# A change to a kernel

A Trainium2 kernel in raw Bass. Each change is traced through the code before it is run; then its result is given, and at the end why.

## The inputs

The reference program's inputs, by name, type and shape:

~~~text
x: float32 [2048, 256]
adj: float32 [2048, 2048]
L0_gnn_Wq: float32 [256, 2048]
L0_gnn_Wk: float32 [256, 2048]
L0_gnn_Wv: float32 [256, 2048]
L0_gnn_Wout: float32 [2048, 256]
L1_gnn_W1: float32 [256, 64]
L1_gnn_W2: float32 [64, 64]
L1_gnn_W3: float32 [256, 64]
L1_gnn_U1: float32 [2, 256, 256]
L1_gnn_U2: float32 [2, 256, 256]
L1_gnn_U3: float32 [2, 256, 256]
L1_gnn_gamma: float32 [256]
L1_gnn_beta: float32 [256]
L2_gnn_W: float32 [256, 256]
L2_gnn_b: float32 [256]
L3_gnn_weight: float32 [256, 256]
~~~

## The kernel

This version passes the check below. Parts that the changes do not touch are left out, as marked.

~~~python
from contextlib import ExitStack
import concourse.bass as bass
from concourse import mybir
F32 = mybir.dt.float32
F16 = mybir.dt.float16
BF16 = mybir.dt.bfloat16
I32 = mybir.dt.int32
U32 = mybir.dt.uint32
ALU = mybir.AluOpType
ACT = mybir.ActivationFunctionType
X = mybir.AxisListType.X
ABSMAX = bass.bass_isa.ReduceOp.absmax
ds = bass.ds
P = 128
N, D, HEADS = 2048, 256, 8
T = N // P
KC = D // P
CH = N // (N // HEADS)
ROWS = N // HEADS
BANK = 512
# ... lines 21 to 27 left out
A_SCALE = 64.0
X_SCALE = 1024.0
# ... lines 30 to 33 left out
L2_ROOM = 128.0
# ... lines 35 to 37 left out
class Chain:
    def __init__(self, engine, sem, base=0):
        self.engine, self.sem, self.base, self.n = engine, sem, base, 0
    def __call__(self, ins):
        self.note(ins)
        self.wait()
    def wait(self):
        self.engine.wait_ge(self.sem, self.base + self.n)
    def note(self, ins):
        self.n += 1
        ins.then_inc(self.sem, 1)
# ... lines 49 to 61 left out
def build(nc, a, out):
    g = ExitStack()
    def sb(stack, name, shape, dt=F32):
        return stack.enter_context(nc.sbuf_tensor(name, shape, dt))
    def ps(stack, name, shape, dt=F32):
        return stack.enter_context(nc.psum_tensor(name, shape, dt))
    with g:
        def phase(run, *args, **kwargs):
            own = []
            def sem(name):
                own.append(nc.alloc_semaphore(name))
                return own[-1]
            run(nc, sb, ps, sem, *args, **kwargs)
            nc.clear_and_free_semaphores(own)
            nc.all_engine_barrier()
        bias_d = nc.dram_tensor("bias_scratch", (T, P, N), F32, kind="Internal").ap()
        at_d = nc.dram_tensor("adjT_scratch", (T, P, 2 * N), F16, kind="Internal").ap()
        x_d = nc.dram_tensor("x_scratch", (P, T, D), F32, kind="Internal").ap()
        acc = sb(g, "acc", [P, T, D])
        ident = sb(g, "ident", [P, P])
        am = sb(g, "am", [P, 4])
        winv = sb(g, "winv", [P, 4])
        sc = sb(g, "sc", [P, 8])
# ... lines 85 to 90 stand in the diff
            hT_hi = sb(c, "hT_hi", [P, KC, N], F16)
# ... lines 92 to 110 stand in the diff
                QT, KT = sb(c1, "logit_q", [P, N]), sb(c1, "logit_k", [P, N])
# ... lines 112 to 118 stand in the diff
                phase(refresh, "u3", XA, XA, ident, halfp, weight=a["L1_gnn_U3"][1], onto=Y)
            AT = sb(c, "adjT", [P, T, 2, T, P], F16)
            W3, bb = sb(c, "l3_w", [P, KC, D]), sb(c, "l2_bias", [P, D])
            l2_out, l3_in, l3_out = sb(c, "l2_out", [P, 2, T]), sb(c, "l3_in", [P, T]), sb(c, "l3_out", [P, T])
            Hq = [sb(c, f"h_{n}", [P, T, D], F16) for n in ("hi", "lo")]
            phase(onward, a, Y, acc, x_d, at_d, AT, at_here, ident, halfp, gb, scales, wtop, W3, bb, l2_out, l3_in, l3_out, Hq)
            phase(last, AT, at_here, ident, ident16, halfp, W3, bb, acc, Y, Hq, l2_out, l3_in, l3_out, out)
        nc.clear_and_free_semaphores(at_here)
def setup(nc, sb, ps, sem, a, bias_d, acc, ident, am, winv, sc, halfp, WH, WL, hT_hi, hT_lo):
    w_loaded = [sem(f"{w}_loaded") for w in ("wq", "wk", "wv", "wout")]
    x_loaded, rest_loaded = sem("x_loaded"), sem("rest_loaded")
    dve, pool = sem("setup_dve"), sem("setup_pool")
    extremes, largest, powers, w_hi, stats_done = sem("extremes"), sem("largest"), sem("powers"), sem("w_hi"), sem("stats_done")
    rstd_done, centred, rectified, h_tp, h_hi, h_lo = (sem(s) for s in ("rstd_done", "centred", "rectified", "h_tp", "h_hi", "h_lo"))
    ident_made = sem("ident_made")
# ... lines 134 to 141 left out
        block = nc.Block()
        with block:
            @block.sync
            def _(sp):
                sp.dma_start(hx[:, :, :], a["x"].rearrange("(t p) d -> p t d", p=P)).then_inc(x_loaded, 16)
                for n, w in enumerate(("Wq", "Wk", "Wv")):
                    sp.dma_start(stage[n][:, :, :], a["L0_gnn_" + w].rearrange("(k p) n -> p k n", p=P)).then_inc(w_loaded[n], 16)
                sp.dma_start(wo[:, :, :], a["L0_gnn_Wout"].rearrange("(t p) d -> p t d", p=P)).then_inc(w_loaded[3], 16)
                sp.wait_ge(extremes, 1)
                for q in range(2):
                    sp.dma_start(acc[:, :, :].rearrange("p (c q) d -> p c q d", q=2)[:, :, q, :],
                                 nodes(a["x"])[:, :, q, :]).then_inc(rest_loaded, 16)
                sp.wait_ge(rest_loaded, 32)
# ... lines 155 to 204 left out
            def _(s):
                for t in range(T):
                    s.wait_ge(centred, t + 1)
                    nc.scalar.activation(hx[:, t, :], hx[:, t, :], ACT.Relu, scale=H_SCALE).then_inc(rectified, 1)
                s.wait_ge(powers, 1)
                for n in range(3):
                    nc.scalar.activation(WH[n][:, :, :], stage[n][:, :, :], ACT.Copy, scale=winv[:, n:n + 1]).then_inc(w_hi, 1)
                for b in range(2 * T // 4):
                    k, t0 = b % KC, b // KC * BANK
                    s.wait_ge(h_tp, b + 1)
                    nc.scalar.activation(hT_hi[:, k, t0:t0 + BANK], tp[b % 2][:, :], ACT.Copy).then_inc(h_hi, 1)
            @block.tensor
            def _(pe):
                pe.wait_ge(ident_made, 1)
                pe.wait_ge(rectified, T)
                for b in range(2 * T // 4):
                    k, t0 = b % KC, b // KC * 4
                    if b >= 2:
                        pe.wait_ge(h_lo, b - 1)
                    for t in range(4):
                        last = nc.tensor.transpose(tp[b % 2][:, t * P:(t + 1) * P], hx[:, t0 + t, k * P:(k + 1) * P], ident[:, :])
                    last.then_inc(h_tp, 1)
def adjacency(nc, sb, ps, sem, adj, bias_d, at_d, sc, ident, deg, row_mask):
    loaded = [sem(f"adj_loaded{u}") for u in range(4)]
    (copied, zeroed, made, dve, tposed, hi_done, lo_done, summed) = (
        sem("adj_" + s) for s in ("copied", "zeroed", "made", "dve", "tposed", "hi", "lo", "summed"))
    stored = [sem(f"bias_stored{q}") for q in range(2)]
    at_stored = [sem(f"at_stored{q}") for q in range(2)]
    rows = adj.rearrange("(q p c) m -> c q p m", q=2, p=P, c=CH)
    AHEAD = 4
    HALF = N // 2
    with ExitStack() as c:
        A = [sb(c, f"adj_rows{u}", [P, N]) for u in range(AHEAD)]
        W = [sb(c, f"adj_permuted{q}", [P, N]) for q in range(2)]
        E = sb(c, "adj_zero", [P, N])
# ... lines 240 to 245 left out
        block = nc.Block()
        with block:
            @block.sync
            def _(sp):
                def store(i, u):
                    n, q, turn = AHEAD * i + u, u % 2, 2 * i + u // 2
                    sp.wait_ge(made, n + 1 + FREE)
                    sp.dma_start(bias_d[ds(n, 1), :, :].rearrange("a p m -> p (a m)"), B[q][:, :]).then_inc(stored[q], 16)
                    sp.wait_ge(lo_done, 2 * n + 2 + 2 * FREE)
                    sp.dma_start(at_d[ds(n, 1), :, :].rearrange("a p m -> p (a m)"),
                                 AT[q][:, :, :, :].rearrange("p x m n -> p (x m n)")).then_inc(at_stored[q], 16)
                for u in range(AHEAD):
                    sp.dma_start(A[u][:, :], rows[u // 2, u % 2, :, :]).then_inc(loaded[u], 16)
                with sp.Fori(0, T // AHEAD) as i:
                    for u in range(AHEAD):
                        store(i, u)
                for q in range(2):
                    sp.wait_ge(stored[q], 16 * CH + 16)
                    sp.wait_ge(at_stored[q], 16 * CH + 16)
            @block.tensor
            def _(pe):
                with pe.Fori(0, T // AHEAD) as i:
                    for u in range(AHEAD):
                        n, q = AHEAD * i + u, u % 2
                        pe.wait_ge(loaded[u], 16 * i + 16)
                        rows_u = permuted(A[u][:, :])
                        for h in range(2):
                            pe.wait_ge(lo_done, 2 * n + h + 1)
                            for t in range(T // 2 * h, T // 2 * (h + 1)):
                                last = nc.tensor.transpose(TP[q][:, t * P:(t + 1) * P], rows_u[:, t // 2, t % 2 * P:(t % 2 + 1) * P], ident[:, :])
                            last.then_inc(tposed, 1)
# ... lines 277 to 299 left out
            def _(v):
# ... lines 301 to 309 left out
                with v.Fori(0, T // AHEAD) as i:
                    for u in range(AHEAD):
# ... lines 312 to 314 left out
                        nc.vector.tensor_scalar(E[:, :], W[q][:, :], 0.0, FAR, ALU.is_equal, ALU.mult).then_inc(zeroed, 1)
                        v.wait_ge(zeroed, n + 1)
                        v.wait_ge(stored[q], 16 * turn + 16)
                        nc.vector.scalar_tensor_tensor(out=B[q][:, :], in0=W[q][:, :], scalar=sc[:, 2:3], in1=E[:, :],
                                                       op0=ALU.mult, op1=ALU.add, accum_out=count[:, ds(n, 1)]).then_inc(made, 1)
# ... lines 320 to 326 left out
                link = Chain(v, dve)
                v.wait_ge(lo_done, 2 * T + 2 * FREE)
                nc.vector.tensor_reduce(deg[:, 1, :], col[:, :, :], X, ALU.add).then_inc(summed, 1)
                v.wait_ge(made, T + FREE)
                link(nc.vector.tensor_scalar(count[:, :], count[:, :], 1.0 / FAR, None, ALU.mult))
                link(nc.vector.scalar_tensor_tensor(out=row_mask[:, 1, 0:T], in0=count[:, :], scalar=0.5, in1=count[:, :],
                                                    op0=ALU.is_ge, op1=ALU.mult))
# ... lines 334 to 344 stand in the diff
    wo_rows = wout.rearrange("(h k p) d -> h p k d", k=KC, p=P)
    with ExitStack() as c:
        VT = [sb(c, f"vT_{n}", [P, KC, N], F16) for n in ("hi", "lo")]
        QT = [sb(c, f"qT_{n}", [P, KC, N], F16) for n in ("hi", "lo")]
        KT = [sb(c, f"kT_{n}", [P, KC, N], F16) for n in ("hi", "lo")]
        VW = [sb(c, f"vw_{n}", [P, T, D], F16) for n in ("hi", "lo")]
        WO = [sb(c, f"wo_{n}", [P, KC, D], F16) for n in ("hi", "lo")]
        wo_st = sb(c, "wo_stage", [P, KC, D])
        B = [sb(c, f"bias{n}", [P, N]) for n in range(2)]
        E = [sb(c, f"e{n}", [P, N]) for n in range(2)]
        EH, EL = (sb(c, f"e_{n}", [P, N], F16) for n in ("hi", "lo"))
# ... lines 356 to 361 stand in the diff
        bank = [L[b // 2][:, b % 2 * BANK:(b % 2 + 1) * BANK] for b in range(4)]
        kinds = [(1, KT), (0, QT), (2, VT), None]
        def m0(par): return small[:, par, 0:1]
        def m1(par): return small[:, par, 1:2]
        def nb(par): return small[:, par, 2:3]
        def ssum(par): return small[:, par, 3:4]
        def masked(par): return small[:, par, 4:5]
        def r(par): return small[:, par, 5:6]
        block = nc.Block()
        with block:
            @block.sync
            def _(sp):
                def bias(t, par):
                    sp.dma_start(B[par][:, :], bias_d[ds(t, 1), :, :].rearrange("a p m -> p (a m)")).then_inc(bias_par[par], 16)
                def turned(i, par):
                    sp.wait_ge(hi_s, i + 1)
                    sp.wait_ge(av_done, i - 1 + PT_FREE)
                    sp.sem_inc(ready, 1)
                    sp.dma_start_transpose(PT[par][0][:, :, :], EH[:, :]).then_inc(hi_turned, 16)
                    sp.wait_ge(lo_s, i + 1 + LO_FREE)
                    sp.sem_inc(ready, 1)
                    sp.dma_start_transpose(PT[par][1][:, :, :], EL[:, :]).then_inc(lo_turned, 16)
                def item(i, after, par):
                    sp.wait_ge(logits_read, 2 * i + 2 + READS_FREE)
                    bias(after, par)
                    turned(i, par)
                def items(h):
                    with sp.Fori(0, T // 2 - 1) as j:
                        for par in range(2):
# ... lines 391 to 406 stand in the diff
            def _(pe):
                def project(h, n):
                    kind = kinds[n]
# ... lines 410 to 437 left out
                def qk(i, t, first=None):
# ... lines 439 to 450 left out
                def av(i, par, h):
                    pe.wait_ge(vw_free, PER_VW * (h + 1) + VW_FREE)
                    pe.wait_ge(av_free, i + 1)
# ... lines 454 to 460 left out
                def items(h):
                    with pe.Fori(0, T // 2 - 1) as j:
                        for par in range(2):
                            t = 2 * j + par
                            qk(T * h + t + 2, t + 2)
# ... lines 466 to 471 stand in the diff
                with pe.Fori(0, HEADS - 1) as h:
                    items(h)
                    for n in range(3):
                        project(h + 1, n)
                    av(T * h + T - 2, 0, h)
                    qk(T * h + T, 0, h + 1)
                    av(T * h + T - 1, 1, h)
                    project(h + 1, 3)
                    qk(T * h + T + 1, 1)
                items(HEADS - 1)
                av(T * HEADS - 2, 0, HEADS - 1)
                av(T * HEADS - 1, 1, HEADS - 1)
            def batch(n, u, b):
                source = VP[b % 2][:, :] if kinds[n] is None else bank[b]
# ... lines 486 to 491 stand in the diff
                    s.wait_ge(maxed, i + 1)
                    nc.scalar.activation(masked(par), nb(par), ACT.Exp, bias=minus[:, 0:1], scale=1.0)
                    nc.scalar.activation(E[par][:, :], E[par][:, :], ACT.Exp, bias=nb(par), scale=sc[:, 0:1],
# ... lines 495 to 498 left out
                    nc.scalar.activation(EH[:, :], E[par][:, :], ACT.Copy, scale=P_SCALE).then_inc(hi_s, 1)
# ... lines 500 to 505 left out
                def begin(h):
                    s.wait_ge(wo_loaded, 16 * (h + 1))
                    nc.scalar.activation(WO[0][:, :, :], wo_st[:, :, :], ACT.Copy, scale=winv[:, 3:4]).then_inc(wo_hi_s, 1)
# ... lines 509 to 513 left out
                def items(h):
                    with s.Fori(0, T // 2 - 1) as j:
                        for par in range(2):
                            exp(T * h + 2 * j + par + 2, par)
# ... lines 518 to 523 left out
            def _(v):
                nc.vector.memset(minus[:, :], MASKED).then_inc(bank_free, BANKS_FREE)
                nc.vector.memset(small[:, :, :], 0.0).then_inc(wo_lo_s, 1)
                v.wait_ge(wo_lo_s, 1)
                v.wait_ge(bank_free, BANKS_FREE)
                nc.vector.memset(small[:, :, :], 0.0).then_inc(logits_read, READS_FREE)
                v.wait_ge(logits_read, READS_FREE)
                nc.vector.memset(small[:, :, :], 0.0).then_inc(vw_free, VW_FREE)
                v.wait_ge(vw_free, VW_FREE)
                nc.vector.memset(small[:, :, :], 0.0).then_inc(av_free, AV_FREE)
                v.wait_ge(av_free, AV_FREE)
                nc.vector.memset(small[:, :, :], 0.0).then_inc(av_done, PT_FREE)
# ... lines 536 to 541 stand in the diff
                def masks(t, par, link):
                    link.note(nc.vector.tensor_copy(small[:, par, 6:8], row_mask[:, :, ds(t, 1)].rearrange("p x a -> p (x a)")))
                def peak(i, t, par, half, link):
# ... lines 545 to 547 left out
                    link.note(nc.vector.tensor_copy(spare[:, half:half + 1], minus[:, :]))
# ... lines 549 to 552 left out
                def peaks(i, t, par, link):
# ... lines 554 to 557 left out
                    nc.vector.tensor_scalar(nb(par), m1(par), sc[:, 1:2], None, ALU.mult).then_inc(maxed, 1)
# ... lines 559 to 568 left out
                def add(i, t, par, link):
                    link.wait()
                    v.wait_ge(av_done, i + 1 + PT_FREE)
                    nc.vector.scalar_tensor_tensor(out=acc[:, ds(t, 1), :].rearrange("p a d -> p (a d)"), in0=AV[par][:, :], scalar=r(par),
                                                   in1=acc[:, ds(t, 1), :].rearrange("p a d -> p (a d)"),
                                                   op0=ALU.mult, op1=ALU.add).then_inc(av_free, 1)
# ... lines 575 to 579 left out
                            nc.vector.scalar_tensor_tensor(out=to[1], in0=source, scalar=VW_SCALE if n == 3 else 1.0, in1=to[0],
                                                           op0=ALU.mult, op1=ALU.subtract).then_inc(vw_free if n == 3 else bank_free, 1)
                def weights(h):
# ... lines 583 to 590 stand in the diff
                            i, t = T * h + 2 * j + par, 2 * j + par
                            lo(i + 1, 1 - par, link)
# ... lines 593 to 611 stand in the diff
                    evacuate(h + 1, 0)
                    lo(T * h + T - 1, 1, link)
# ... lines 614 to 618 left out
                    add(T * h + T - 1, T - 1, 1, link)
                    evacuate(h + 1, 3)
# ... lines 621 to 707 stand in the diff
    asked, powed, aimed, made, tp_s, xt_s, prod_s, cut_s, lo_s, dve = (
        sem("onw_" + s) for s in ("asked", "powed", "aimed", "made", "turned", "xT", "product", "cut", "lo", "dve"))
# ... lines 710 to 712 left out
    with ExitStack() as c:
        w2, wT = sb(c, "l2_w", [P, KC, D]), sb(c, "l2_wT", [P, KC, D])
        row, ones = sb(c, "l2_b_row", [1, D]), sb(c, "l2_ones", [1, P])
# ... lines 716 to 722 left out
        w_tp, bc = ps(c, "l2_tp", [P, BANK]), ps(c, "l2_bc", [P, D])
# ... lines 724 to 726 left out
        block = nc.Block()
        with block:
            @block.sync
            def _(sp):
                sp.dma_start(w2[:, :, :], a["L2_gnn_W"].rearrange("(k p) n -> p k n", p=P)).then_inc(w_loaded, 16)
                sp.dma_start(W3[:, :, :], a["L3_gnn_weight"].rearrange("(k p) n -> p k n", p=P)).then_inc(w_loaded, 16)
                sp.dma_start(row[:, :], a["L2_gnn_b"].rearrange("(a d) -> a d", a=1)).then_inc(w_loaded, 16)
                for b in range(QUADS):
                    sp.dma_start(add[:, QUAD * b:QUAD * (b + 1), :], shifted_d[:, QUAD * b:QUAD * (b + 1), :]).then_inc(x_here[b], 16)
                sp.wait_ge(w_loaded, 48)
                for b in range(QUADS):
                    sp.wait_ge(x_here[b], 16)
                for t in range(T):
                    sp.dma_start(AT[:, t, :, :, :].rearrange("p x m n -> p (x m n)"), at_d[t, :, :]).then_inc(at_here[t], 16)
            @block.gpsimd
            def _(pl):
                def power(n):
                    x, b = ASKS[n]
                    q = slice(QUAD * b, QUAD * (b + 1))
                    pl.wait_ge(asked, n + 1)
                    nc.gpsimd.tensor_tensor(rstd[:, x, q], rstd[:, x, q], halfp[:, q], ALU.pow).then_inc(powed, 1)
                for n in range(len(ASKS)):
                    power(n)
# ... lines 750 to 884 left out
def last(nc, sb, ps, sem, AT, at_here, ident, ident16, halfp, W3, bb, acc, spent, Hq, l2_out, l3_in, l3_out, out):
    biased, prod_s, added, asked, powed, aimed, made, tp_s, xt_s, u_s, hi_s, lo_s, sum_s, xs_s, final, stored, dve = (
# ... lines 887 to 891 left out
    with ExitStack() as c:
# ... lines 893 to 904 left out
        block = nc.Block()
        with block:
            @block.sync
            def _(sp):
                for t in range(T):
                    sp.wait_ge(final, t + 1)
                    sp.dma_start(nodes(out)[:, t // 2, t % 2, :], acc[:, t, :]).then_inc(stored, 16)
                sp.wait_ge(stored, 16 * T)
            @block.gpsimd
            def _(pl):
                def bias(tiles):
# ... lines 916 to 1007 left out
            def _(v):
# ... lines 1009 to 1019 left out
                def aim(b):
                    q = slice(QUAD * b, QUAD * (b + 1))
                    link.wait()
                    nc.vector.tensor_scalar(rstd[:, q], mv[:, q, 1], LN_EPS, None, ALU.add).then_inc(asked, 1)
                    v.wait_ge(powed, b + 1)
# ... lines 1025 to 1036 left out
                        remainder(t // QUAD - 1)
                remainder(QUADS - 1)
                for t in range(T):
# ... lines 1040 to 1049 stand in the diff
    with ExitStack() as c:
        if norm:
            stats, mv, rstd = sb(c, name + "_stats", [P, T, 6]), sb(c, name + "_mv", [P, T, 2]), sb(c, name + "_rstd", [P, T])
        if parts:
            rest = sb(c, name + "_rest", [P, T, D])
        if turn:
            xT = [sb(c, f"{name}_xT{n}", [P, KC, BANK]) for n in range(2)]
            TP = [[ps(c, f"{name}_tp{n}{k}", [P, BANK]) for k in range(KC)] for n in range(2)]
        if weight is not None:
            W = sb(c, name + "_w", [P, KC, D])
            U = [ps(c, f"{name}_u{n}", [P, BANK]) for n in range(2)]
        if logits is not None:
            w1, w2, w3, QT, KT = logits
            Q, K = ps(c, name + "_q", [64, BANK]), ps(c, name + "_k", [P, BANK])
# ... lines 1064 to 1069 stand in the diff
                    sp.dma_start(W[:, :, :], weight.rearrange("(k p) d -> p k d", p=P)).then_inc(w_loaded, 16)
            @block.gpsimd
            def _(pl):
                if norm:
                    pl.wait_ge(stats_done, 1)
                    nc.gpsimd.tensor_tensor(rstd[:, :], rstd[:, :], halfp[:, :], ALU.pow).then_inc(rstd_done, 1)
                if bias is not None:
                    for t in range(T):
                        pl.wait_ge(centred, t + 1)
                        nc.gpsimd.tensor_tensor(bias[0][:, t, :], bias[0][:, t, :], bias[1][:, :], ALU.add).then_inc(biased, 1)
            if turn:
                @block.tensor
                def _(pe):
                    def turned(b):
                        if norm:
                            pe.wait_ge(ready, QUAD * b + QUAD)
                        if b >= 2:
                            pe.wait_ge(xt_s, KC * (b - 1))
# ... lines 1088 to 1090 left out
                        last.then_inc(tp_s, 1)
                    def products(b):
                        pe.wait_ge(xt_s, KC * (b + 1))
                        x = xT[b % 2]
                        if weight is not None:
                            if b:
                                pe.wait_ge(u_read, QUAD * b)
# ... lines 1098 to 1101 left out
                        if logits is not None:
                            if b:
                                pe.wait_ge(q_read, 2 * b)
                            for o, w in ((Q, w1[:, :, :]), (K, w3x)):
                                for k in range(KC):
                                    last = nc.tensor.matmul(o[:, :], w[:, k, :], x[:, k, :], start=(k == 0), stop=(k == 1))
# ... lines 1108 to 1113 stand in the diff
                            products(b - 1)
                    products(QUADS - 1)
                    if logits is not None:
                        pe.wait_ge(q_read, 2 * QUADS)
                        for b in range(QUADS):
                            nc.tensor.matmul(TP[b // 2][b % 2][:, :], w2x, QT[0:64, b * BANK:(b + 1) * BANK],
                                             start=True, stop=True).then_inc(w2_s, 1)
            @block.scalar
            def _(s):
                for b in range(QUADS + 2):
                    if norm and b < QUADS:
                        for t in range(QUAD * b, QUAD * b + QUAD):
                            s.wait_ge(centred, t + 1)
                            nc.scalar.activation(dst[:, t, :], dst[:, t, :], ACT.Relu).then_inc(ready, 1)
                    if turn and 1 <= b <= QUADS:
                        s.wait_ge(tp_s, b)
                        if b >= 3:
                            s.wait_ge(prod_s, b - 2)
# ... lines 1132 to 1142 left out
            def _(v):
                link = Chain(v, dve)
                def read(b):
# ... lines 1146 to 1153 left out
                    if logits is not None:
                        nc.vector.tensor_copy(QT[0:64, b * BANK:(b + 1) * BANK], Q[:, :]).then_inc(q_read, 1)
                        nc.vector.tensor_copy(in_order(KT[:, :])[:, QUAD // 2 * b:QUAD // 2 * (b + 1), :, :],
                                              K[:, :].rearrange("d (c q p) -> d c q p", q=2, p=P)).then_inc(q_read, 1)
                def cut(b):
                    tiles = range(QUAD * b, QUAD * b + QUAD)
                    v.wait_ge(scaled, QUAD * b + QUAD)
                    for t in tiles:
                        link.note(nc.vector.tensor_copy(parts[0][:, t, :], rest[:, t, :]))
                    link.wait()
# ... lines 1164 to 1166 left out
                    if lo_gain is not None:
                        link.wait()
                        for t in tiles:
                            link.note(nc.vector.tensor_scalar(parts[1][:, t, :], rest[:, t, :], lo_gain, None, ALU.mult))
                if norm:
                    normalize_stats(nc, v, link, src, stats, mv)
                    nc.vector.tensor_scalar(rstd[:, :], mv[:, :, 1], LN_EPS, None, ALU.add).then_inc(stats_done, 1)
                    v.wait_ge(rstd_done, 1)
# ... lines 1175 to 1180 stand in the diff
                    if parts and b:
                        cut(b - 1)
                if parts:
                    cut(QUADS - 1)
                if logits is not None:
                    for b in range(QUADS):
                        v.wait_ge(w2_s, b + 1)
                        nc.vector.tensor_copy(QT[:, b * BANK:(b + 1) * BANK], TP[b // 2][b % 2][:, :]).then_inc(w2_read, 1)
def nucleus(nc, sb, ps, sem, name, QT, KT, parts, out, ident, diffusion):
    weights, at_d, scales, ident16, y, sc, Xp, Xf, Xb, step = diffusion
    jobs = [(Xp, 2)] if step == 0 else [(Xf, 1), (Xb, 1)]
    (u_loaded, hi_loaded, lo_loaded, s_prod, rsc_s, xs_s, parts_s, rest_cut, s_tp, s_xt, weighted, y_s) = (
        sem(f"{name}_{s}") for s in ("u_loaded", "at_hi", "at_lo", "s_product", "row_scales", "xs", "xs_hi", "xs_lo", "xs_turned",
                                     "xs_T", "weighted", "y"))
    (scores, peaked, exped, masked_s, rs_s, tp_s, hi_s, rest_s, lo_s, prod_s, out_s, minus_made) = (
        sem(f"{name}_{s}") for s in ("scores", "peaked", "exped", "masked", "kept_inverse", "turned", "hi", "rest", "lo", "product",
                                     "out", "minus_made"))
    (asked, flagged, pchain) = (sem(f"{name}_{s}") for s in ("asked", "flagged", "pool_chain"))
# ... lines 1199 to 1202 left out
    with ExitStack() as c:
# ... lines 1204 to 1212 left out
        small = sb(c, name + "_small", [P, 12, G])
        top, kept = sb(c, name + "_top", [P, G, 8]), sb(c, name + "_kept", [P, G, 8])
# ... lines 1215 to 1239 left out
        SP = L[1][:, 3 * BANK:4 * BANK]
# ... lines 1241 to 1245 left out
        block = nc.Block()
        with block:
            @block.sync
            def _(sp):
                for n, u in enumerate(weights):
                    sp.dma_start(U[:, n, :, :], u.rearrange("(k p) d -> p k d", p=P)).then_inc(u_loaded, 16)
                for t in range(T):
                    if t:
                        sp.wait_ge(s_prod, len(jobs) * t)
                    sp.dma_start(AH[:, :, :].rearrange("p m n -> p (m n)"), at_d[t, :, 0:N]).then_inc(hi_loaded, 16)
                    sp.dma_start(AL[:, :, :].rearrange("p m n -> p (m n)"), at_d[t, :, N:2 * N]).then_inc(lo_loaded, 16)
            @block.tensor
            def _(pe):
# ... lines 1259 to 1290 left out
                def logits(g, k):
# ... lines 1292 to 1498 left out
            def _(pl):
                link = Chain(pl, pchain)
                def spread(n):
                    pl.wait_ge(asked, n)
                    link(nc.gpsimd.partition_all_reduce(got[:, :], ask[:, :], P, ABSMAX))
                    nc.gpsimd.tensor_copy(flag[:, :], got[:, :]).then_inc(flagged, 1)
                for n in range((9, 4)[step]):
                    spread(n + 1)
# ... lines 1507 to 1509 left out
                def link(ins):
                    v.drain()
# ... lines 1512 to 1892 left out
def finish(nc, sb, ps, sem, acc, out):
    stored = sem("out_stored")
    block = nc.Block()
    with block:
        @block.sync
        def _(sp):
            for q in range(2):
                sp.dma_start(nodes(out)[:, :, q, :], acc[:, :, :].rearrange("p (c q) d -> p c q d", q=2)[:, :, q, :]).then_inc(stored, 16)
            sp.wait_ge(stored, 32)
_INS = ["x", "adj", "L0_gnn_Wq", "L0_gnn_Wk", "L0_gnn_Wv", "L0_gnn_Wout", "L1_gnn_W1", "L1_gnn_W2", "L1_gnn_W3", "L1_gnn_U1",
        "L1_gnn_U2", "L1_gnn_U3", "L1_gnn_gamma", "L1_gnn_beta", "L2_gnn_W", "L2_gnn_b", "L3_gnn_weight"]
def kernel(**inputs):
# ... lines 1905 to 1910 left out
    for name in _INS:
        a = _np.ascontiguousarray(inputs[name])
        arrays[f"in_{name}_dram"] = a
        args[name] = nc.dram_tensor(f"in_{name}_dram", a.shape, _mybir.dt.from_np(a.dtype), kind="ExternalInput").ap()
# ... lines 1915 to 1918 left out
~~~

## The check

Each version is built for the chip and then run in the instruction-level simulator with its race detector on. The run must end, and the outputs must be finite and agree with the reference within bounds. A version can fail by a data race, a semaphore race, a deadlock, NaN or inf, wrong values, a read of memory that it has not written, or a refusal by the build. The simulator fills memory that was never written with NaN and refuses most reads of bytes that still belong to an earlier tile.

## Change 1, to the kernel above

~~~diff
--- before.py
+++ after.py
@@ -85,6 +85,10 @@
         halfp = sb(g, "halfp", [P, T])
         deg = sb(g, "deg", [P, 2, T])
         row_mask = sb(g, "row_mask", [P, 2, 2 * T])
+        scales = sb(g, "scales", [P, 4, T])
+        wtop = sb(g, "weight_tops", [P, 8])
+        ident16 = sb(g, "ident16", [P, P], BF16)
+        gb = sb(g, "gamma_beta", [P, 2, D])
         with ExitStack() as c:
             WH = [sb(c, f"w{n}_hi", [P, KC, N], F16) for n in "qkv"]
             WL = [sb(c, f"w{n}_lo", [P, KC, N], F16) for n in "qkv"]
@@ -92,19 +96,15 @@
             hT_lo = sb(c, "hT_lo", [P, KC, N], F16)
             phase(setup, a, bias_d, acc, ident, am, winv, sc, halfp, WH, WL, hT_hi, hT_lo)
             phase(adjacency, a["adj"], bias_d, at_d, sc, ident, deg, row_mask)
-            phase(attend, a["L0_gnn_Wout"], bias_d, acc, ident, winv, sc, WH, WL, hT_hi, hT_lo, row_mask)
+            phase(attend, a["L0_gnn_Wout"], bias_d, acc, ident, winv, sc, WH, WL, hT_hi, hT_lo, row_mask,
+                  (a, deg, scales, ident16, halfp, gb, x_d, wtop))
         at_here = [nc.alloc_semaphore(f"adjT_here{t}") for t in range(T)]
-        scales = sb(g, "scales", [P, 4, T])
-        wtop = sb(g, "weight_tops", [P, 8])
-        ident16 = sb(g, "ident16", [P, P], BF16)
         with ExitStack() as c:
-            gb = sb(c, "gamma_beta", [P, 2, D])
             Y = sb(c, "y", [P, T, D])
             XA = acc
             with ExitStack() as c1:
                 w1, w3 = sb(c1, "w1", [P, KC, 64]), sb(c1, "w3", [P, KC, 2, 64])
                 w2 = sb(c1, "w2", [64, 2, 64])
-                phase(prepare, a, deg, scales, ident, ident16, halfp, w1, w2, w3, gb, sc, acc, Y, x_d, wtop)
                 Xp = [sb(c1, f"x_{n}", [P, T, D], F16) for n in ("hi", "lo")]
                 Xf = [sb(c1, f"xf_{n}", [P, T, D], F16) for n in ("hi", "lo")]
                 Xb = [sb(c1, f"xb_{n}", [P, T, D], F16) for n in ("hi", "lo")]
@@ -112,7 +112,7 @@
                 for step in range(2):
                     X_ = (Y, XA)[step]
                     phase(refresh, f"qk{step}", acc if step == 0 else XA, X_, ident, halfp, norm=(step == 0),
-                          logits=(w1, w2, w3, QT, KT), parts=Xp, rows=X_SCALE)
+                          logits=(w1, w2, w3, QT, KT), raw=[a["L1_gnn_" + w] for w in ("W1", "W2", "W3")], parts=Xp, rows=X_SCALE)
                     phase(nucleus, f"nuc{step}", QT, KT, Xp, XA, ident,
                           ([a["L1_gnn_U1"][step], a["L1_gnn_U2"][step]] + [a["L1_gnn_U3"][0]] * step, at_d, scales, ident16, Y, sc,
                            Xp, Xf, Xb, step))
@@ -334,11 +334,16 @@
                 link(nc.vector.tensor_scalar(row_mask[:, 0, 0:T], row_mask[:, 1, 0:T], 0.0, FAR, ALU.is_equal, ALU.mult))
                 link(nc.vector.tensor_scalar(row_mask[:, 0, 0:T], row_mask[:, 0, 0:T], sc[:, 3:4], None, ALU.add))
                 link(nc.vector.tensor_copy(row_mask[:, :, T], row_mask[:, :, 0]))
-def attend(nc, sb, ps, sem, wout, bias_d, acc, ident, winv, sc, WH, WL, hT_hi, hT_lo, row_mask):
+def attend(nc, sb, ps, sem, wout, bias_d, acc, ident, winv, sc, WH, WL, hT_hi, hT_lo, row_mask, later):
     (wo_loaded, wo_hi_s, wo_lo_s, proj, proj_hi, bank_free, vw_free, scores, logits_read, bias_loaded, maxed, exped,
      hi_s, lo_s, hi_turned, lo_turned, av_done, av_free, chain, ready) = (sem("att_" + s) for s in (
         "wo_loaded", "wo_hi", "wo_lo", "proj", "proj_hi", "bank_free", "vw_free", "scores", "logits_read", "bias_loaded", "maxed",
         "exped", "hi", "lo", "hi_turned", "lo_turned", "av_done", "av_free", "chain", "ready"))
+    a, deg, scales, ident16, halfp, gb, x_d, wtop = later
+    raw_here, params_here, vec, bases, powed, ratios, largest, spread, shifted_s = (sem("later_" + s) for s in (
+        "raw_weights", "params", "vec", "bases", "powed", "ratios", "largest", "spread", "shifted"))
+    SHIFT_RING = 2
+    x_stored = [sem(f"x_stored{n}") for n in range(SHIFT_RING)]
     bias_par = [bias_loaded, sem("att_bias_loaded1")]
     BANKS_FREE, VW_FREE, READS_FREE, AV_FREE, PT_FREE, LO_FREE = 4, 2, 4, 2, 2, 1
     PER_HEAD, KQV, PER_VW = 32, 24, 8
@@ -356,6 +361,12 @@
         PT = [[sb(c, f"pT{q}_{n}", [P, T, P], F16) for n in ("hi", "lo")] for q in range(2)]
         small = sb(c, "att_small", [P, 2, 8])
         minus, spare = sb(c, "minus", [P, 1]), sb(c, "att_spare", [P, 2])
+        raw = [E[1][:, n * BANK:(n + 1) * BANK].rearrange("p (k n) -> p k n", k=KC) for n in range(2)]
+        row, ones = E[1][0:1, 2 * BANK:3 * BANK], E[1][0:1, 3 * BANK:3 * BANK + P]
+        base = E[1][:, 3 * BANK + P:3 * BANK + P + 2 * T].rearrange("p (a t) -> p a t", a=2)
+        ratio = E[1][:, 3 * BANK + P + 2 * T:3 * BANK + P + 3 * T]
+        zero, top = sb(c, "deg_zero", [P, T]), sb(c, "tops", [P, 8])
+        shifted = wo_st
         L = [ps(c, f"logits{n}", [P, 2 * BANK]) for n in range(2)]
         VP = [ps(c, f"vw_ps{n}", [P, BANK]) for n in range(2)]
         AV = [ps(c, f"av{n}", [P, D]) for n in range(2)]
@@ -391,16 +402,38 @@
                             item(T * h + 2 * j + par, 2 * j + par + 2, par)
                     for par in range(2):
                         item(T * h + T - 2 + par, par, par)
+                def store(t):
+                    sp.wait_ge(shifted_s, t + 1)
+                    sp.dma_start(x_d[:, t, :], shifted[:, t % SHIFT_RING, :]).then_inc(x_stored[t % SHIFT_RING], 16)
+                def last_items():
+                    for t in range(T):
+                        i = T * (HEADS - 1) + t
+                        if t < T - 2:
+                            item(i, t + 2, t % 2)
+                        else:
+                            item(i, t % 2, t % 2)
+                        if t >= SHIFT_RING:
+                            store(t - SHIFT_RING)
+                    for t in range(T - SHIFT_RING, T):
+                        store(t)
+                def later_loads():
+                    for n, w in enumerate(("L3_gnn_weight", "L2_gnn_W")):
+                        sp.dma_start(raw[n], a[w].rearrange("(k p) n -> p k n", p=P)).then_inc(raw_here, 16)
+                    sp.dma_start(row[:, 0:D], a["L1_gnn_gamma"].rearrange("(a d) -> a d", a=1)).then_inc(params_here, 16)
+                    sp.dma_start(row[:, D:2 * D], a["L1_gnn_beta"].rearrange("(a d) -> a d", a=1)).then_inc(params_here, 16)
                 def weights(h):
                     sp.wait_ge(wo_lo_s, h + 1)
                     sp.dma_start(wo_st[:, :, :], wo_rows[ds(h, 1), :, :, :].rearrange("a p k d -> p (a k) d")).then_inc(wo_loaded, 16)
                 weights(0)
                 bias(0, 0)
                 bias(1, 1)
+                later_loads()
                 with sp.Fori(0, HEADS - 1) as h:
                     weights(h + 1)
                     items(h)
-                items(HEADS - 1)
+                last_items()
+                for par in range(SHIFT_RING):
+                    sp.wait_ge(x_stored[par], 16 * (T // SHIFT_RING + 1))
                 for par in range(2):
                     sp.wait_ge(bias_par[par], 16 * (HEADS * T // 2 + 1))
             @block.tensor
@@ -466,6 +499,11 @@
                             av(T * h + t, par, h)
                 for n in range(3):
                     project(0, n)
+                pe.wait_ge(params_here, 32)
+                pe.wait_ge(vec, 1)
+                for n in range(2):
+                    last = nc.tensor.matmul(AV[n][:, :], ones, row[:, n * D:(n + 1) * D], start=True, stop=True)
+                last.then_inc(spread, 1)
                 qk(0, 0, 0)
                 project(0, 3)
                 qk(1, 1)
@@ -486,6 +524,14 @@
                 return source.rearrange("p (a b) -> p a b", a=2), [
                     VW[x][:, ds(2 * (4 * u + b), 2), :] if kinds[n] is None else kinds[n][1][x][:, :, ds((4 * u + b) * ROWS, ROWS)]
                     for x in range(2)]
+            @block.gpsimd
+            def _(pl):
+                pl.wait_ge(bases, 1)
+                for n in range(2):
+                    power = nc.gpsimd.tensor_tensor(scales[:, 2 + n, :], base[:, n, :], halfp[:, :], ALU.pow)
+                power.then_inc(powed, 1)
+                pl.wait_ge(ratios, 1)
+                nc.gpsimd.partition_all_reduce(top[:, 4:7], top[:, 0:3], P, ABSMAX).then_inc(largest, 1)
             @block.scalar
             def _(s):
                 def exp(i, par):
@@ -536,6 +582,9 @@
                 v.wait_ge(av_done, PT_FREE)
                 nc.vector.memset(small[:, :, :], 0.0).then_inc(lo_s, LO_FREE)
                 v.wait_ge(lo_s, LO_FREE)
+                for x_free in x_stored:
+                    nc.vector.memset(small[:, :, :], 0.0).then_inc(x_free, 16)
+                    v.wait_ge(x_free, 16)
                 for turned in (hi_turned, lo_turned):
                     nc.vector.memset(small[:, :, :], 0.0).then_inc(turned, 16)
                     v.wait_ge(turned, 16)
@@ -583,8 +632,48 @@
                     v.wait_ge(wo_hi_s, h + 1)
                     nc.vector.scalar_tensor_tensor(out=WO[1][:, :, :], in0=wo_st[:, :, :], scalar=winv[:, 3:4], in1=WO[0][:, :, :],
                                                    op0=ALU.mult, op1=ALU.subtract).then_inc(wo_lo_s, 1)
+                vlink = Chain(v, vec)
+                def degree_terms():
+                    vlink(nc.vector.memset(ones, 1.0))
+                    vlink(nc.vector.tensor_scalar(ident16[:, :], ident[:, :], A_SCALE, None, ALU.mult))
+                    vlink(nc.vector.tensor_scalar(scales[:, 0:2, :], deg[:, :, :], 1.0, 1e-12, ALU.add, ALU.max))
+                    vlink(nc.vector.reciprocal(scales[:, 0:2, :], scales[:, 0:2, :]))
+                    vlink.note(nc.vector.scalar_tensor_tensor(out=ratio, in0=deg[:, 0, :], scalar=1.0, in1=scales[:, 1, :],
+                                                              op0=ALU.add, op1=ALU.mult))
+                    vlink.note(nc.vector.tensor_scalar(base[:, 0, :], deg[:, 0, :], 1e-8, None, ALU.add))
+                    vlink(nc.vector.tensor_scalar(zero[:, :], deg[:, 0, :], 1.0, 0.0, ALU.add, ALU.is_equal))
+                    nc.vector.scalar_tensor_tensor(out=base[:, 1, :], in0=deg[:, 0, :], scalar=1.0, in1=zero[:, :],
+                                                   op0=ALU.add, op1=ALU.add).then_inc(bases, 1)
+                def weight_tops():
+                    v.wait_ge(raw_here, 32)
+                    for n in range(2):
+                        vlink.note(nc.vector.tensor_reduce(top[:, 4 + n:5 + n], raw[n], mybir.AxisListType.XY, ALU.max, apply_absolute_value=True))
+                    vlink.note(nc.vector.tensor_reduce(top[:, 0:1], ratio, X, ALU.max))
+                    vlink.wait()
+                    nc.vector.tensor_scalar(top[:, 1:3], top[:, 4:6], 1e-30, None, ALU.max).then_inc(ratios, 1)
+                    v.wait_ge(powed, 1)
+                def gamma_beta():
+                    v.wait_ge(spread, 1)
+                    for n in range(2):
+                        vlink.note(nc.vector.tensor_copy(gb[:, n, :], AV[n][:, :]))
+                    vlink.wait()
+                def shift(i, t, par):
+                    v.wait_ge(av_free, i + 1 + AV_FREE)
+                    v.wait_ge(x_stored[par], 8 * (t - par) + 16)
+                    nc.vector.tensor_tensor(shifted[:, par, :], acc[:, ds(t, 1), :].rearrange("p a d -> p (a d)"), gb[:, 1, :],
+                                            ALU.add).then_inc(shifted_s, 1)
+                def tops_apart():
+                    vlink(nc.vector.tensor_scalar(zero[:, :], zero[:, :], -1.0, 1.0, ALU.mult, ALU.add))
+                    vlink.note(nc.vector.tensor_tensor(scales[:, 3, :], scales[:, 3, :], zero[:, :], ALU.mult))
+                    v.wait_ge(largest, 1)
+                    vlink(nc.vector.tensor_scalar(top[:, 4:7].bitcast(U32), top[:, 4:7].bitcast(U32), 0x7F800000, None, ALU.bitwise_and))
+                    vlink.note(nc.vector.tensor_scalar(wtop[:, 0:1], top[:, 5:6], 1.0 / 64.0, None, ALU.mult))
+                    vlink.note(nc.vector.tensor_scalar(wtop[:, 1:2], top[:, 6:7], L2_ROOM, None, ALU.mult))
+                    vlink(nc.vector.tensor_scalar(sc[:, 7:8], top[:, 4:5], 1.0 / X_SCALE, None, ALU.mult))
+                    vlink.note(nc.vector.reciprocal(wtop[:, 2:4], wtop[:, 0:2]))
+                    vlink.note(nc.vector.reciprocal(sc[:, 6:7], sc[:, 7:8]))
                 LINKS = 6
-                def items(h):
+                def items(h, ends=False):
                     with v.Fori(0, T // 2 - 1) as j:
                         link = Chain(v, chain, 10 + h * (LINKS * T) + j * (2 * LINKS))
                         for par in range(2):
@@ -593,19 +682,25 @@
                             peaks(i + 2, t + 2, par, link)
                             add(i, t, par, link)
                             masks(t + 3, 1 - par, link)
+                            if ends:
+                                shift(i, t, par)
                     return Chain(v, chain, 10 + h * (LINKS * T) + (T - 2) * LINKS)
+                degree_terms()
                 weights(0)
                 for n in range(3):
                     evacuate(0, n)
+                gamma_beta()
                 link = Chain(v, chain)
                 masks(0, 0, link)
                 link.wait()
                 peaks(0, 0, 0, link)
                 masks(1, 1, link)
                 evacuate(0, 3)
+                weight_tops()
                 lo(0, 0, link)
                 peaks(1, 1, 1, link)
                 masks(2, 0, link)
+                tops_apart()
                 with v.Fori(0, HEADS - 1) as h:
                     link = items(h)
                     weights(h + 1)
@@ -621,87 +716,12 @@
                     lo(T * h + T, 0, link)
                     peaks(T * h + T + 1, 1, 1, link)
                     masks(2, 0, link)
-                link = items(HEADS - 1)
+                link = items(HEADS - 1, ends=True)
                 lo(T * HEADS - 1, 1, link)
                 add(T * HEADS - 2, T - 2, 0, link)
+                shift(T * HEADS - 2, T - 2, 0)
                 add(T * HEADS - 1, T - 1, 1, link)
-def prepare(nc, sb, ps, sem, a, deg, scales, ident, ident16, halfp, w1, w2, w3, gb, sc, acc, shifted, x_d, wtop):
-    loaded, stored, dve, bases, powed, vec_done, spread, ratios, largest, beta_in, gb_in, w_loaded = (sem("prep_" + s) for s in (
-        "loaded", "stored", "dve", "bases", "powed", "vec", "spread", "ratios", "largest", "beta", "gamma_beta", "w_loaded"))
-    with ExitStack() as c:
-        row = sb(c, "gamma_beta_row", [1, 2 * D])
-        ones = sb(c, "ones_row", [1, P])
-        base = sb(c, "deg_base", [P, 2, T])
-        zero = sb(c, "deg_zero", [P, T])
-        ratio, top = sb(c, "deg_ratio", [P, T]), sb(c, "tops", [P, 8])
-        last_w = [sb(c, f"l{n}_raw", [P, KC, D]) for n in (3, 2)]
-        bc = ps(c, "gamma_beta_ps", [P, 2 * D])
-        block = nc.Block()
-        with block:
-            @block.sync
-            def _(sp):
-                for n, w in enumerate(("L3_gnn_weight", "L2_gnn_W")):
-                    sp.dma_start(last_w[n][:, :, :], a[w].rearrange("(k p) n -> p k n", p=P)).then_inc(w_loaded, 16)
-                sp.dma_start(row[:, 0:D], a["L1_gnn_gamma"].rearrange("(a d) -> a d", a=1)).then_inc(loaded, 16)
-                sp.dma_start(row[:, D:2 * D], a["L1_gnn_beta"].rearrange("(a d) -> a d", a=1)).then_inc(loaded, 16)
-                sp.dma_start(w1[:, :, :], a["L1_gnn_W1"].rearrange("(k p) n -> p k n", p=P)).then_inc(loaded, 16)
-                for n in range(2):
-                    sp.dma_start(w3[:, :, n, :], a["L1_gnn_W3"].rearrange("(k p) n -> p k n", p=P)).then_inc(loaded, 16)
-                    sp.dma_start(w2[:, n, :], a["L1_gnn_W2"]).then_inc(loaded, 16)
-                for b in range(4):
-                    sp.wait_ge(beta_in, 4 * b + 4)
-                    sp.dma_start(x_d[:, 4 * b:4 * b + 4, :], shifted[:, 4 * b:4 * b + 4, :]).then_inc(stored, 16)
-                sp.wait_ge(loaded, 16 * 7)
-                sp.wait_ge(stored, 64)
-            @block.vector
-            def _(v):
-                link = Chain(v, dve)
-                link(nc.vector.memset(ones[:, :], 1.0))
-                link(nc.vector.tensor_scalar(ident16[:, :], ident[:, :], A_SCALE, None, ALU.mult))
-                link(nc.vector.tensor_scalar(scales[:, 0:2, :], deg[:, :, :], 1.0, 1e-12, ALU.add, ALU.max))
-                link(nc.vector.reciprocal(scales[:, 0:2, :], scales[:, 0:2, :]))
-                link(nc.vector.scalar_tensor_tensor(out=ratio[:, :], in0=deg[:, 0, :], scalar=1.0, in1=scales[:, 1, :],
-                                                    op0=ALU.add, op1=ALU.mult))
-                v.wait_ge(w_loaded, 32)
-                for n in range(2):
-                    link.note(nc.vector.tensor_reduce(top[:, 4 + n:5 + n], last_w[n][:, :, :], mybir.AxisListType.XY, ALU.max, apply_absolute_value=True))
-                link.note(nc.vector.tensor_reduce(top[:, 0:1], ratio[:, :], X, ALU.max))
-                link.wait()
-                nc.vector.tensor_scalar(top[:, 1:3], top[:, 4:6], 1e-30, None, ALU.max).then_inc(ratios, 1)
-                link(nc.vector.tensor_scalar(base[:, 0, :], deg[:, 0, :], 1e-8, None, ALU.add))
-                link(nc.vector.tensor_scalar(zero[:, :], deg[:, 0, :], 1.0, 0.0, ALU.add, ALU.is_equal))
-                nc.vector.scalar_tensor_tensor(out=base[:, 1, :], in0=deg[:, 0, :], scalar=1.0, in1=zero[:, :],
-                                               op0=ALU.add, op1=ALU.add).then_inc(bases, 1)
-                v.wait_ge(powed, 1)
-                link(nc.vector.tensor_scalar(zero[:, :], zero[:, :], -1.0, 1.0, ALU.mult, ALU.add))
-                nc.vector.tensor_tensor(scales[:, 3, :], scales[:, 3, :], zero[:, :], ALU.mult).then_inc(vec_done, 1)
-                v.wait_ge(spread, 1)
-                nc.vector.tensor_copy(gb[:, :, :].rearrange("p a d -> p (a d)"), bc[:, :]).then_inc(gb_in, 1)
-                v.wait_ge(gb_in, 1)
-                for t in range(T):
-                    nc.vector.tensor_tensor(shifted[:, t, :], acc[:, t, :], gb[:, 1, :], ALU.add).then_inc(beta_in, 1)
-                v.wait_ge(loaded, 16 * 7)
-                nc.vector.tensor_scalar(w3[:, :, :, :], w3[:, :, :, :], 0.5, None, ALU.mult).then_inc(vec_done, 1)
-                v.wait_ge(largest, 1)
-                link(nc.vector.tensor_scalar(top[:, 4:7].bitcast(U32), top[:, 4:7].bitcast(U32), 0x7F800000, None, ALU.bitwise_and))
-                link.note(nc.vector.tensor_scalar(wtop[:, 0:1], top[:, 5:6], 1.0 / 64.0, None, ALU.mult))
-                link.note(nc.vector.tensor_scalar(wtop[:, 1:2], top[:, 6:7], L2_ROOM, None, ALU.mult))
-                link(nc.vector.tensor_scalar(sc[:, 7:8], top[:, 4:5], 1.0 / X_SCALE, None, ALU.mult))
-                link.note(nc.vector.reciprocal(wtop[:, 2:4], wtop[:, 0:2]))
-                nc.vector.reciprocal(sc[:, 6:7], sc[:, 7:8]).then_inc(vec_done, 1)
-            @block.gpsimd
-            def _(pl):
-                pl.wait_ge(bases, 1)
-                for n in range(2):
-                    last = nc.gpsimd.tensor_tensor(scales[:, 2 + n, :], base[:, n, :], halfp[:, :], ALU.pow)
-                last.then_inc(powed, 1)
-                pl.wait_ge(ratios, 1)
-                nc.gpsimd.partition_all_reduce(top[:, 4:7], top[:, 0:3], P, ABSMAX).then_inc(largest, 1)
-            @block.tensor
-            def _(pe):
-                pe.wait_ge(loaded, 16 * 7)
-                pe.wait_ge(dve, 1)
-                nc.tensor.matmul(bc[:, :], ones[:, :], row[:, :], start=True, stop=True).then_inc(spread, 1)
+                shift(T * HEADS - 1, T - 1, 1)
 def onward(nc, sb, ps, sem, a, src, add, shifted_d, at_d, AT, at_here, ident, halfp, gb, scales, wtop, W3, bb, l2_out, l3_in, l3_out, Hq):
     w_loaded, turned_w, copied_w, rows_done, one = (sem("onw_" + s) for s in ("w_loaded", "turned_w", "copied_w", "rows", "one"))
     x_here = [sem(f"onw_x_here{b}") for b in range(4)]
@@ -1040,10 +1060,10 @@
                     v.wait_ge(xs_s, t + 1)
                     nc.vector.tensor_tensor(acc[:, t, :], acc[:, t, :], xs[:, t % QUAD, :], ALU.add).then_inc(final, 1)
 def refresh(nc, sb, ps, sem, name, src, dst, ident, halfp, norm=False, weight=None, onto=None, logits=None,
-            parts=None, rows=None, bias=None, lo_gain=None):
-    (stats_done, rstd_done, dve, centred, ready, tp_s, xt_s, prod_s, u_read, q_s, q_read, w_loaded, scaled, biased, w2_s, w2_read) = (
+            raw=None, parts=None, rows=None, bias=None, lo_gain=None):
+    (stats_done, rstd_done, dve, centred, ready, tp_s, xt_s, prod_s, u_read, q_s, q_read, w_loaded, scaled, biased, w2_s, w2_read, halved) = (
         sem(f"{name}_{s}") for s in ("stats_done", "rstd_done", "dve", "centred", "ready", "turned", "xT", "product", "u_read",
-                                     "qk", "qk_read", "w_loaded", "scaled", "biased", "w2", "w2_read"))
+                                     "qk", "qk_read", "w_loaded", "scaled", "biased", "w2", "w2_read", "halved"))
     QUAD = 4
     QUADS = T // QUAD
     turn = weight is not None or logits is not None
@@ -1064,6 +1084,13 @@
             w2x, w3x = w2[:, :, :].rearrange("p a n -> p (a n)"), w3[:, :, :, :].rearrange("p k a n -> p k (a n)")
         block = nc.Block()
         with block:
+            if norm:
+                @block.sync
+                def _(sp):
+                    sp.dma_start(w1[:, :, :], raw[0].rearrange("(k p) n -> p k n", p=P)).then_inc(w_loaded, 16)
+                    for n in range(2):
+                        sp.dma_start(w3[:, :, n, :], raw[2].rearrange("(k p) n -> p k n", p=P)).then_inc(w_loaded, 16)
+                        sp.dma_start(w2[:, n, :], raw[1]).then_inc(w_loaded, 16)
             if weight is not None:
                 @block.sync
                 def _(sp):
@@ -1108,6 +1135,8 @@
                         last.then_inc(prod_s, 1)
                     if weight is not None:
                         pe.wait_ge(w_loaded, 16)
+                    if norm:
+                        pe.wait_ge(halved, 1)
                     for b in range(QUADS):
                         turned(b)
                         if b:
@@ -1175,6 +1204,9 @@
                     for t in range(T):
                         nc.vector.tensor_scalar(dst[:, t, :], src[:, t, :], mv[:, t, 0:1], rstd[:, t:t + 1],
                                                 ALU.subtract, ALU.mult).then_inc(centred, 1)
+                        if t == 0:
+                            v.wait_ge(w_loaded, 16 * 5)
+                            nc.vector.tensor_scalar(w3[:, :, :, :], w3[:, :, :, :], 0.5, None, ALU.mult).then_inc(halved, 1)
                 for b in range(QUADS):
                     if turn:
                         read(b)
~~~

### Trace

1. The diff in order:
   - `build`: `scales`, `wtop`, `ident16`, `gb` move to the outer stack; `attend` gets a tuple; `prepare` goes; `refresh` gets `raw`.
   - `attend` header: nine semaphores and two `x_stored`.
   - Buffers: `raw`, `row`, `ones`, `base`, `ratio` are views of `E[1]`; `zero`, `top` are new; `shifted = wo_st`.
   - SP: `store`, `last_items`, `later_loads`, a final wait.
   - PE: two matmuls into `AV[0]`, `AV[1]`. Pool: a new block.
   - DVE: `x_stored` seeds, `degree_terms`, `weight_tops`, `gamma_beta`, `shift`, `tops_apart`.
   - `refresh`: weight loads, `halved`.

2. Does `attend` fit? Bytes per partition.
   - Outer stack: acc 16384, ident 512, am 16, winv 16, sc 32, halfp 64, deg 128, row_mask 256, scales 256, wtop 32, ident16 256, gb 2048; sum 20000.
   - WH and WL 49152, hT 16384: running 85536.
   - VT, QT, KT 49152; VW 16384; WO 2048; wo_st 2048; B 16384; E 16384; EH and EL 8192; PT 16384; small 64; minus 4; spare 8; zero 64; top 32; sum 127148.
   - Total 212684. The Trainium skill on SBUF gives 224 KiB less 16 KiB scratch, about 208 KiB, or about 212,800 bytes. That leaves little over 100 bytes. Rounding the four smallest to 32 bytes adds 84. It fits, narrowly; the allocator's exact rounding is not printed.

3. Views of `E[1]` (2048 floats): raw 0–1023, row 1024–1535, ones 1536–1663, base 1664–1695, ratio 1696–1711. They are disjoint. The first overwriter is `peaks(1, 1, 1, link)`; `peaks(0, 0, 0, link)` uses par 0. Who still reads `E[1]` then?
   - row and ones: the PE matmuls; `gamma_beta` has `v.wait_ge(spread, 1)`, and matmuls complete in order.
   - raw and ratio: `weight_tops` notes its three reductions and calls `vlink.wait()`.
   - base: Pool reads it; `v.wait_ge(powed, 1)` ends `weight_tops`. Only the second power increments. Each Q7 core takes its share of the first before the second, and the second completes on all eight cores, so the first has read too.
   All three come before `peaks(1, ...)` on DVE.

4. Are the views written before they are read? `raw_here` and `params_here` each get two DMAs and are waited at 32, the full sum, so no partial count passes. `ones` is the first `vlink` call and PE waits `vec` at 1; that call waits before any further increment, so 1 means the memset. `base[:, 0, :]` is noted and covered by the next call's wait; `base[:, 1, :]` carries `bases`. `zero` is complete before its read, by `vlink`.

5. AV banks. PE writes both, DVE copies after `spread`. Could `av(0)` overwrite early, since `av_free` starts at 2 and it needs only 1? It also needs `vw_free` at 8 + 2 = 10, and those eight come from `evacuate(0, 3)`, which DVE issues after `gamma_beta`'s `vlink.wait()`. Closed, for AV[1] too. While DVE copies, PE proceeds to qk in L and projection in VP, not AV.

6. Does the start deadlock? PE reaches the new waits after `project(0, 0..2)`; their evacuations precede `gamma_beta` on DVE. `degree_terms` waits on nothing but itself. Pool needs `bases`, then `ratios`; DVE needs `powed`, then `largest`. SP loads start without waits. There is no cycle.

7. `top`: DVE reduces into columns 4 and 5, reads them into 1 and 2 with `ratios`; Pool then reads 0–2 and writes 4–6, and DVE waits `largest`. Column 0 is waited with the reductions. In `tops_apart`, the wait in `vlink(... sc[:, 7:8] ...)` covers both `wtop` writes before the reciprocal. `scales[:, 3, :]` is read after `powed`. The chain base of 10 holds because all this counts on `vec`, not `chain`.

8. `wo_st` as the shift ring. The last load is `weights(7)` at h = 6. ACT's read ends by `wo_hi_s`, and DVE's remainder read comes before `items(HEADS - 1, ends=True)`. No later load exists.
   - Counts, seed 16: t = 0 waits 8·0 + 16 = 16; t = 2 waits 32, so store(0) has finished; t = 14 waits 128 = 16 + 7·16, stores 0 to 12 of the even slot; t = 15 waits 128 likewise.
   - The final SP wait is 16·(8 + 1) = 144 = 16 + 8·16.
   - Each slot has one store in flight, so a shared count cannot be filled by a later one.

9. Does `shift` see the finished acc? It waits `av_free` at i + 1 + 2, which `add(i)` reaches. `gb` was waited. Neither `shift` adds a `chain` note.

10. Can SP and DVE block each other in the last head? SP: item(t), then store(t − 2).
   - `shift(t)` needs store(t − 2), which follows item(t); item(t) waits `lo_s` for lo(i), which DVE issues in the trip of t − 1, before `shift(t)`.
   - store(t − 2) needs `shift(t - 2)`, which precedes lo(i) on DVE, already awaited by item(t).
   - On DVE ahead of `shift(t)`: lo(i+1) and peaks(i+2) need the transposes of item i and the bias loaded by item i, both issued before store(t − 2); add(i) needs av(i), likewise fed by item(t).
   - End: item(15), store(13), store(14), store(15); `shift(15)` needs store(13). No cycle.

11. `last_items` against the old `items`: t = 0 takes `item(112, 2, 0)`; t = 13 takes `(125, 15, 1)`; t = 14 and 15 take `(126, 0, 0)`, `(127, 1, 1)`. The bias counts match the final wait. The stores are plain DMAs beside SP's transposes; the Trainium skill on DMA says a transpose next to ordinary DMAs needs nothing.

12. `refresh` with `norm`: five DMAs, waited at 80 by DVE, then w3 is halved in place and `halved` released. PE waits `halved` before `turned(0)`, which covers w1 and w2 as well through DVE's wait. Step 1 has no norm and reuses the loaded weights, so halving occurs once. `raw[0..2]` are W1, W2, W3 in the order used.

13. Removed waits: prepare's `loaded` 112 is split into `params_here` and `w_loaded`; `stored` becomes `x_stored`, so x_d is complete before `onward`; `vec_done` was never waited, and a phase barrier follows. `gb`, `scales`, `wtop`, `sc[:, 6:8]` and `ident16` are all written in `attend` before their later readers.

14. Operands: the fp32 matmul has K = 1, 256 columns, under one bank. Pool touches only SBUF. All DVE inputs start at partition 0.

15. No fault is found. The riskiest new access is DVE's overwrite of `E[1]` in `peaks(1, ...)`, closed by `v.wait_ge(powed, 1)` and the waits before it; the residual risk is the narrow margin of space. The version should pass.

Verdict before the run: it passes the check (chance of passing: 83 in 100).

### Result

The version passed the check. It also gave the right result on a Trainium2 chip.

## Why change 1 passed

A near version failed with a semaphore race:

~~~text
SemaphoreRace: DVE (I-5352) waits for semaphore $122 later_x_stored >= 48, which can be met by SP (I-1047) (incremented it to 48) and also by SP (I-1058) (incremented it to 64): on hardware the wait may pass after either.
~~~

From that version to this one:

~~~diff
--- before.py
+++ after.py
@@ -341,7 +341,8 @@
         "exped", "hi", "lo", "hi_turned", "lo_turned", "av_done", "av_free", "chain", "ready"))
     a, deg, scales, ident16, halfp, gb, x_d, wtop = later
-    raw_here, params_here, x_stored, vec, bases, powed, ratios, largest, spread, shifted_s = (sem("later_" + s) for s in (
-        "raw_weights", "params", "x_stored", "vec", "bases", "powed", "ratios", "largest", "spread", "shifted"))
+    raw_here, params_here, vec, bases, powed, ratios, largest, spread, shifted_s = (sem("later_" + s) for s in (
+        "raw_weights", "params", "vec", "bases", "powed", "ratios", "largest", "spread", "shifted"))
     SHIFT_RING = 2
+    x_stored = [sem(f"x_stored{n}") for n in range(SHIFT_RING)]
     bias_par = [bias_loaded, sem("att_bias_loaded1")]
     BANKS_FREE, VW_FREE, READS_FREE, AV_FREE, PT_FREE, LO_FREE = 4, 2, 4, 2, 2, 1
@@ -404,5 +405,5 @@
                 def store(t):
                     sp.wait_ge(shifted_s, t + 1)
-                    sp.dma_start(x_d[:, t, :], shifted[:, t % SHIFT_RING, :]).then_inc(x_stored, 16)
+                    sp.dma_start(x_d[:, t, :], shifted[:, t % SHIFT_RING, :]).then_inc(x_stored[t % SHIFT_RING], 16)
                 def last_items():
                     for t in range(T):
@@ -432,5 +433,6 @@
                     items(h)
                 last_items()
-                sp.wait_ge(x_stored, 16 * (T + SHIFT_RING))
+                for par in range(SHIFT_RING):
+                    sp.wait_ge(x_stored[par], 16 * (T // SHIFT_RING + 1))
                 for par in range(2):
                     sp.wait_ge(bias_par[par], 16 * (HEADS * T // 2 + 1))
@@ -581,6 +583,7 @@
                 nc.vector.memset(small[:, :, :], 0.0).then_inc(lo_s, LO_FREE)
                 v.wait_ge(lo_s, LO_FREE)
-                nc.vector.memset(small[:, :, :], 0.0).then_inc(x_stored, 16 * SHIFT_RING)
-                v.wait_ge(x_stored, 16 * SHIFT_RING)
+                for x_free in x_stored:
+                    nc.vector.memset(small[:, :, :], 0.0).then_inc(x_free, 16)
+                    v.wait_ge(x_free, 16)
                 for turned in (hi_turned, lo_turned):
                     nc.vector.memset(small[:, :, :], 0.0).then_inc(turned, 16)
@@ -657,5 +660,5 @@
                 def shift(i, t, par):
                     v.wait_ge(av_free, i + 1 + AV_FREE)
-                    v.wait_ge(x_stored, 16 * t + 16)
+                    v.wait_ge(x_stored[par], 8 * (t - par) + 16)
                     nc.vector.tensor_tensor(shifted[:, par, :], acc[:, ds(t, 1), :].rearrange("p a d -> p (a d)"), gb[:, 1, :],
                                             ALU.add).then_inc(shifted_s, 1)
~~~

The fragile place is the two-slot ring `shifted = wo_st`: `shift` at t = 2 overwrites slot 0, which store(0) must have read.

In the near version both slots counted on one `x_stored`, seeded with 32. store(0) brings it to 48 and store(1) to 64, and `v.wait_ge(x_stored, 16 * t + 16)` asks for 48 at t = 2. store(1) waits for `shift(1)`, which the seed admits, and not for store(0), so both stores can be in flight. The message names that wait with SP I-1047 (to 48) and I-1058 (to 64); after the seed of 32 only `store` increments it, so by these counts they are store(0) and store(1).

The rule stands in the Trainium skill on DMA: with two DMAs in flight on one semaphore, early engine completions of the later can fill the count, so where a wait asks for a partial total, each in-flight slot gets its own.

This version has `x_stored[t % SHIFT_RING]` and `v.wait_ge(x_stored[par], 8 * (t - par) + 16)`. At t = 2 that is 32: seed 16 plus store(0). The next store of a slot waits on `shifted_s`, hence on a `shift` that already waited for the previous store. One store per semaphore is in flight, so each count has one meaning. The last wait is 144 = 16 + 8·16. This version passed in the simulator and gave the right result on the chip; no chip run of the near version is shown.

The trace in hindsight. Step 8 decided it: its counts 16, 32, 128 and 144 recount, and a semaphore for each slot is what the near version lacked. Step 15 nevertheless ranks the `E[1]` overwrite as riskiest.

Step 12 is false where it says "in the order used": the loads use `raw[0]`, `raw[2]`, `raw[1]`; each still reaches its own buffer. Step 1 is false where it says that `scales`, `wtop` and `ident16` move to the outer stack: they were on `g` before and are only allocated earlier; of the four only `gb` moves, from `c` to `g`. Step 6 is false where it says "SP loads start without waits": `weights(0)` stands before them on SP and waits for `wo_lo_s`, which a seed memset on DVE meets, so there is still no cycle.

Step 2's total of 212684 recounts; the build accepted it, which settles the doubt about rounding. Steps 3, 5, 6 and 10 lean on left-out bodies (`peak`, `qk`, `av`, `evacuate`, `lo`) for who writes `E[1]`, which banks are used and what is awaited; the simulator pass bears them out only for that run.

To carry over. When a change adds a ring of buffers drained by DMAs, check whether two of those DMAs can be in flight on one semaphore while a wait asks for a partial total; a semaphore per slot, with one transfer in flight each, gives the count one meaning.
